# A change to a kernel

A Trainium2 kernel in raw Bass. Each change is traced through the code before it is run; then its result is given, and at the end why.

## The inputs

The reference program's inputs, by name, type and shape:

~~~text
L0_attn_x: float32 [1, 2048, 512]
L0_attn_w_qkv: float32 [512, 1536]
L0_attn_w_out: float32 [512, 512]
L0_attn_q_gain: float32 [16]
L0_ffn_gate_w: float32 [512, 8]
L0_ffn_w_gate: float32 [8, 512, 352]
L0_ffn_w_up: float32 [8, 512, 352]
L0_ffn_w_down: float32 [8, 352, 512]
L0_ffn_sw_gate: float32 [512, 704]
L0_ffn_sw_up: float32 [512, 704]
L0_ffn_sw_down: float32 [704, 512]
~~~

## The kernel

This version passes the check below. Parts that the changes do not touch are left out, as marked.

~~~python
from contextlib import ExitStack
import numpy as np
import concourse.bass as bass
import concourse.mybir as mybir
F32 = mybir.dt.float32
F32R = mybir.dt.float32r
BF16 = mybir.dt.bfloat16
I32 = mybir.dt.int32
U32 = mybir.dt.uint32
ALU = mybir.AluOpType
ACT = mybir.ActivationFunctionType
AX = mybir.AxisListType.X
P = 128
T, D = 2048, 512
NT, KC = T // P, D // P
HEADS, HD = 16, 32
HG = 4
NG = HEADS // HG
CH = 512
NC, TPC = T // CH, CH // P
E, TOPK, FH, FS = 8, 2, 352, 704
MAX_TILES = TOPK * T // P + E - 1
UNIT_EPS, LN_EPS = 1e-6, 1e-5
MASKED = -1.0e30
RSQRT_GUESS = float(0x5F3759DF)
# ... lines 26 to 56 stand in the diff
def step_of(slot):
    i = max(n for n in range(NC) if STEP_AT[n] <= slot)
    return i, slot - STEP_AT[i]
def build(nc, x, w_qkv, w_out, q_gain, gate_w, w_gate, w_up, w_down, sw_gate, sw_up, sw_down,
          rope_cos, rope_sin, numbers, out):
    with ExitStack() as ctx:
        def sem(name):
            return ctx.enter_context(nc.semaphore(name))
        BASE = -(-nc.sbuf_base // 32) * 32
        TOP = 229344
        def at(name, offset, shape, dt):
            size = int(np.prod(shape[1:])) * (2 if dt == BF16 else 4)
            assert BASE + offset + size <= TOP, (name, offset, size)
            return nc.alloc_sbuf_tensor_at(name, shape, dt, offset=BASE + offset)
        xT_h = at("xT_h", 0, [P, KC, T], F32R)
        xT_l = at("xT_l", 32768, [P, KC, T], F32R)
        k_stack = at("k_stack", 65536, [P, HG, T], F32R)
        q_stack = at("q_stack", 98304, [P, 2, HG, CH], F32R)
        v_sb = at("v_sb", 114688, [P, NT, P], F32)
        wqkv_h = at("wqkv_h", 122880, [P, KC, 3 * P], F32R)
        wqkv_l = at("wqkv_l", 129024, [P, KC, 3 * P], F32R)
# ... lines 78 to 88 stand in the diff
        sin = at("sin", 204800, [P, NC, TPC, HD // 2], F32)
        ident = at("ident", 208896, [P, P], F32)
        ident_r = at("ident_r", 206848, [P, P], F32R)
        ident_b = at("ident_b", 209408, [P, P], BF16)
        mask_b = at("mask_b", 209664, [P, P], BF16)
        ones = at("ones", 209920, [P, HD], F32)
# ... lines 95 to 97 left out
        sq_sum = at("sq_sum", 210208, [P, 2, TPC, HG], F32)
        inv_norm = at("inv_norm", 210464, [P, 2, TPC, HG], F32)
        newton = at("newton", 210592, [P, 2, TPC, HG], F32)
        shift_now = at("shift_now", 212128, [P, 2], F32)
        inv_col = at("inv_col", 210720, [P, CH // 32], F32)
        scores = ctx.enter_context(nc.psum_tensor("scores", [P, 2, 2, CH], F32))
# ... lines 104 to 109 stand in the diff
        x_loaded = [sem(f"x_loaded{n}") for n in range(4)]
        x_turned, xT_high, xT_low = sem("x_turned"), sem("xT_high"), sem("xT_low")
        w_loaded, w_high, w_low = sem("w_loaded"), sem("w_high"), sem("w_low")
        qkv_done, qkv_copied = sem("qkv_done"), sem("qkv_copied")
# ... lines 114 to 121 stand in the diff
        y_copied, y_ready = sem("y_copied"), sem("y_ready")
        y_stored = [sem(f"y_stored{n}") for n in range(2)]
        x1T_h = at("x1T_h", 0, [P, KC, T], F32R)
        x1T_l = at("x1T_l", 32768, [P, KC, T], F32R)
        x1 = at("x1", 65536, [P, NT, D], F32)
        x_res = at("x_res", 193536, [P, 4, D], F32)
        rows = at("rows", 106496, [P, 4, D], F32)
        y_raw = at("y_raw", 114688, [P, 4, NG, P], F32)
        wo_l = at("wo_l", 122880, [P, NG, D], F32R)
# ... lines 131 to 138 left out
        GATE, UP, DOWN = 0, 2 * KC * FH, 4 * KC * FH
# ... lines 140 to 145 left out
        stage = at("stage", 201728, [P, 2, D], F32)
# ... lines 147 to 155 left out
        before = at("before", R0 + 4096, [P, 2, NT, E], F32)
# ... lines 157 to 163 left out
        tiles_of = at("tiles_of", 206240, [P, E], F32)
# ... lines 165 to 232 left out
        RAW_AT = [0, KC * FH, 2 * KC * FH]
# ... lines 234 to 253 left out
        def load_y(sp, t):
            sp.dma_start(y_of(t), y_dram[:, :, t * P:(t + 1) * P].rearrange("g p t -> p g t")).then_inc(y_loaded[t % 4], 16)
            sp.dma_start(x_of(t), x_rows[t * P:(t + 1) * P, :]).then_inc(y_loaded[t % 4], 16)
        def load_piece(sp, lot, piece):
# ... lines 258 to 261 left out
            src, to = weights_of(lot)[piece], raw[:, RAW_AT[piece]:]
            if piece < 2:
                sp.dma_start(to[:, 0:KC * FH].rearrange("p (k n) -> p k n", k=KC), src.rearrange("(k p) n -> p k n", p=P)).then_inc(ffn_loaded[piece], 16)
            else:
                sp.dma_start(to[:, 0:2 * D].rearrange("p (k n) -> p k n", k=2), src[0:2 * P].rearrange("(k p) n -> p k n", p=P)).then_inc(ffn_loaded[piece], 16)
                sp.dma_start(to[0:FH - 2 * P, 2 * D:3 * D], src[2 * P:FH]).then_inc(ffn_loaded[piece], 16)
        def tail_sync(sp):
            sp.wait_ge(pv_done, SLOTS * NG)
            for n in range(2):
                sp.wait_ge(y_stored[n], 16 * NC * NG // 2)
            for t in range(TPC, NT):
# ... lines 273 to 277 left out
                if t == 2 * TPC - 1:
                    sp.wait_ge(sums_done, len(ADDING) * NG)
# ... lines 280 to 283 left out
            def store_half(t):
                sp.wait_ge(down_read, t + 1)
                sp.dma_start(half_dram[t * P:(t + 1) * P, :], stage[:, t % 2]).then_inc(half_stored[t % 2], 16)
# ... lines 287 to 314 left out
        def tail_tensor(pe):
            pe.wait_ge(wo_high, 2)
            pe.wait_ge(wo_low, 2)
            for t in range(NT):
# ... lines 319 to 322 left out
                for m, (ys, ws) in enumerate(((y_h, wo_h), (y_l, wo_h), (y_h, wo_l))):
                    for g in range(NG):
                        mm = nc.tensor.matmul(z_ps[t % 2], ys[:, t % 2, g, :], ws[:, g, :],
                                              start=(m == 0 and g == 0), stop=(m == 2 and g == NG - 1))
                mm.then_inc(projected, 1)
# ... lines 328 to 356 left out
        def pe_tile(pe, j, half, odd):
# ... lines 358 to 367 left out
            if has_last(j):
# ... lines 369 to 371 left out
                for k, (k0, kn) in enumerate(HC):
                    mm = nc.tensor.transpose(ht_ps[0:kn, k * P:(k + 1) * P], hidden[:, k0:k0 + kn], ident[:])
# ... lines 374 to 380 left out
        def pe_tile_down(pe, j):
# ... lines 382 to 386 left out
            for m, (hs, low) in enumerate(((ht_h, 0), (ht_l, 0), (ht_h, 1))):
                for k, (k0, kn) in enumerate(HC):
                    mm = nc.tensor.matmul(out_tile[:], hs[0:kn, k, :], moving(slot_before, DOWN + (low * 3 + k) * D, D, kn),
                                          start=(m == 0 and k == 0), stop=(m == 2 and k == 2))
            mm.then_inc(tile_done, 1)
        def tile_product(to, slot, first):
            for m, (xs, low) in enumerate(((xt_h, 0), (xt_l, 0), (xt_h, 1))):
                for k in range(KC):
                    mm = nc.tensor.matmul(to[:, 0:FH], xs[:, k, :], moving(slot, first + (low * KC + k) * FH, FH),
                                          start=(m == 0 and k == 0), stop=(m == 2 and k == KC - 1))
            return mm
        def turn_x_tile(pe, i, half, odd):
# ... lines 399 to 406 left out
            for k in range(KC):
                mm = nc.tensor.transpose(xt_ps[:, k * P:(k + 1) * P], x_tile[:, odd, k * P:(k + 1) * P], ident[:])
            mm.then_inc(xs_turned, 1)
        def pe_turn_x1(pe, s):
# ... lines 411 to 413 left out
            for k in range(KC):
                mm = nc.tensor.transpose(x1T_ps[s % 2][:, k * P:(k + 1) * P], x1[:, s, k * P:(k + 1) * P], ident[:])
            mm.then_inc(x1_turned, 1)
        def pe_logits(pe, s):
# ... lines 418 to 420 left out
            for m, (xs, n) in enumerate(((x1T_h, 2 * E), (x1T_l, E))):
                for k in range(KC):
                    mm = nc.tensor.matmul(logits_ps[:, first:first + n], xs[:, k, s * P:(s + 1) * P], gw_split[:, k, 0:n],
                                          start=(m == 0 and k == 0), stop=(m == 1 and k == KC - 1))
            mm.then_inc(logits_done, 1)
        def moving(slot, first, n, rows_=P):
            return ffn_w[0:rows_, bass.ds(slot, 1), first:first + n].rearrange("p a n -> p (a n)")
        def pe_shared(pe, half):
# ... lines 429 to 434 left out
            for c in range(NC + 1):
                for hc, (h0, hn) in enumerate(HC):
                    b = half * NC + c
                    if c < NC:
# ... lines 439 to 441 left out
                        for which, at_ in enumerate((GATE, UP)):
                            for m, (xs, low) in enumerate(((x1T_h, 0), (x1T_l, 0), (x1T_h, 1))):
                                for k in range(KC):
                                    mm = nc.tensor.matmul(scores[0:hn, which, n % 2, :], stationary(slot, at_, low, k, h0, hn),
# ... lines 446 to 469 left out
                    if hc == 0 and c:
# ... lines 471 to 473 left out
                        for tt in range(TPC):
# ... lines 475 to 477 left out
                            for m, (hs, low) in enumerate(((hid_h, 0), (hid_l, 0), (hid_h, 1))):
                                for k, (k0, kn) in enumerate(HC):
                                    first = DOWN + (low * 3 + k) * D
                                    mm = nc.tensor.matmul(bank[n % 2][:], hs[0:kn, k, tt * P:(tt + 1) * P], ffn_w[0:kn, slot, first:first + D],
# ... lines 482 to 519 left out
        def act_tile(act, j, half, odd):
# ... lines 521 to 525 left out
            if has_last(j):
# ... lines 527 to 530 left out
                nc.scalar.copy(ht_h[0:FH - 2 * P, 2], ht_ps[0:FH - 2 * P, 2 * P:3 * P]).then_inc(ht_high, 1)
            if has_next(j):
                act_split_x(act, j + 1, 1 - odd)
            if has_last(j):
# ... lines 535 to 540 left out
                nc.scalar.copy(y_tile[:, 1 - odd], out_tile[:]).then_inc(tile_copied, 1)
                act.wait_ge(tile_copied, j)
                act.dma_start(ys_dram[bass.ds((j - 1) * P, P), :], y_tile[:, 1 - odd]).then_inc(ys_stored[1 - odd], 16)
        def act_norm(act, c, src, done, tiles=TPC):
            act.wait_ge(ln_ready, c + 1 if done is x1_ready else NC + c + 1)
# ... lines 546 to 551 left out
        def act_shared(act, half):
            for c in range(NC):
                b = half * NC + c
                for hc, (h0, hn) in enumerate(HC):
# ... lines 556 to 567 left out
                    nc.scalar.copy(hid_h[0:hn, hc], silu[0:hn, n % 2]).then_inc(hid_high, 1)
# ... lines 569 to 578 left out
        def layernorm(n, c):
# ... lines 580 to 582 left out
            nc.vector.tensor_scalar(var_eps[:], moments[:, :, 1], LN_EPS, None, ALU.add).then_inc(ln_steps, 1)
# ... lines 584 to 596 left out
        def tail_vector(dve):
            for t in range(NT + 2):
                if t < NT:
# ... lines 600 to 604 left out
                    nc.vector.tensor_tensor(rows[:, t % 4], z_ps[t % 2], x_of(t), ALU.add).then_inc(res_added, 1)
                    dve.wait_ge(res_added, t + 1)
                    nc.vector.bn_stats(stats[:, t % TPC], rows[:, t % 4]).then_inc(ln_steps, 1)
# ... lines 608 to 625 left out
            for i in range(TPC // 2, TPC):
                t = NT - TPC + i
                nc.vector.tensor_scalar(x1[:, t], x1[:, t], moments[:, i, 0:1], rstd[:, i:i + 1],
                                        ALU.subtract, ALU.mult).then_inc(last_ready, 1)
        def dve_split_x(dve, i):
            dve.wait_ge(xt_high, i + 1)
            nc.vector.tensor_tensor(xt_l[:], xt_ps.rearrange("p (k n) -> p k n", k=KC), xt_h[:].bitcast(F32),
                                    ALU.subtract).then_inc(xt_low, 1)
        def dve_tile(dve, j, half, odd):
            if has_last(j):
# ... lines 636 to 638 left out
                nc.vector.tensor_tensor(ht_l[0:FH - 2 * P, 2], ht_ps[0:FH - 2 * P, 2 * P:3 * P],
                                        ht_h[0:FH - 2 * P, 2].bitcast(F32), ALU.subtract).then_inc(ht_low, 1)
# ... lines 641 to 652 left out
        def dve_x1T(dve, s):
            dve.wait_ge(x1T_high, s + 1)
            nc.vector.tensor_tensor(x1T_l[:, :, s * P:(s + 1) * P],
                                    x1T_ps[s % 2].rearrange("p (k n) -> p k n", k=KC),
                                    x1T_h[:, :, s * P:(s + 1) * P].bitcast(F32), ALU.subtract).then_inc(x1T_low, 1)
        def dve_shared(dve, half):
            for c in range(NC):
                b = half * NC + c
                for hc, (h0, hn) in enumerate(HC):
# ... lines 662 to 667 left out
                    nc.vector.tensor_tensor(hid_l[0:hn, hc], silu[0:hn, n % 2], hid_h[0:hn, hc].bitcast(F32), ALU.subtract).then_inc(hid_low, 1)
# ... lines 669 to 679 left out
                for tt in range(TPC):
                    n = 4 * b + tt
                    dve.wait_ge(down_done, n + 1)
                    if half == 0:
                        if n >= 2:
                            dve.wait_ge(half_stored[n % 2], 16 * (n // 2))
                        nc.vector.tensor_copy(stage[:, n % 2], bank[n % 2][:]).then_inc(down_read, 1)
                    else:
                        t = n - NT
                        nc.vector.tensor_tensor(x1[:, t], bank[n % 2][:], x1[:, t], ALU.add).then_inc(down_read, 1)
                        dve.wait_ge(down_read, n + 1)
                        nc.vector.bn_stats(stats[:, tt], x1[:, t]).then_inc(ln_steps, 1)
        def add_extras(dve, t):
            dve.wait_ge(gathered[t % 4], 32 * (t // 4 + 1))
            dve.wait_ge(half_added, t + 1)
            for k in range(TOPK):
                nc.vector.scalar_tensor_tensor(x1[:, t], extra[:, t % 4, 1 + k], weight[:, k, t:t + 1], x1[:, t],
                                               ALU.mult, ALU.add).then_inc(extras_added, 1)
# ... lines 698 to 702 left out
        step = [0]
        def done(inst):
            inst.then_inc(router_steps, 1)
            step[0] += 1
            nc.vector.wait_ge(router_steps, step[0])
        def router(dve, part):
            ve = nc.vector
# ... lines 710 to 720 left out
            elif part == 1:
# ... lines 722 to 726 left out
                for k in range(TOPK):
                    done(ve.tensor_tensor(chosen[:, k], tile_numbers[:, 0:E].unsqueeze(1).broadcast_to(wide),
                                          top_float[:, :, k:k + 1].broadcast_to(wide), ALU.is_equal))
                done(ve.tensor_tensor(chosen_b[:], chosen[:, 0], chosen[:, 1], ALU.add))
                assert step[0] == CHOSEN_STEPS
            elif part == 2:
                dve.wait_ge(counted, 1)
                done(ve.tensor_copy(total[:], counts_ps[:, NT * E:2 * NT * E].rearrange("p (t e) -> p t e", e=E)))
                src = total[:]
                for n, far in enumerate((1, 2, 4, 8)):
                    to = before[:, n % 2]
                    done(ve.tensor_copy(to[:, 0:far], src[:, 0:far]))
# ... lines 739 to 745 stand in the diff
                src = tiles_of[:]
                for n, far in enumerate((1, 2, 4)):
                    to = tile_end[:, n % 2]
                    done(ve.tensor_copy(to[:, 0:far], src[:, 0:far]))
                    done(ve.tensor_tensor(to[:, far:E], src[:, far:E], src[:, 0:E - far], ALU.add))
                    src = to
                done(ve.tensor_tensor(tile_start[:], src, tiles_of[:], ALU.subtract))
                done(ve.scalar_tensor_tensor(place[:], tile_start[:].unsqueeze(1).broadcast_to(wide), float(P), before[:, 0], ALU.mult, ALU.add))
                done(ve.tensor_tensor(place[:], place[:], counts_ps[:, 0:NT * E].rearrange("p (t e) -> p t e", e=E), ALU.add))
                for k in range(TOPK):
                    done(ve.tensor_tensor(product[:], chosen[:, k], place[:], ALU.mult))
# ... lines 757 to 778 left out
        def split_piece(pool, lot, piece):
# ... lines 780 to 782 left out
            for src, (high, low) in areas:
                one = ones[0:src.shape[0], 0:1].broadcast_to(list(src.shape))
                last = nc.gpsimd.tensor_tensor(high, src, one, ALU.mult)
            last.then_inc(ffn_high, 1)
            pool.wait_ge(ffn_high, m + 1)
            for src, (high, low) in areas:
                last = nc.gpsimd.tensor_tensor(low, src, high.bitcast(F32), ALU.subtract)
# ... lines 790 to 795 stand in the diff
            nc.gpsimd.tensor_tensor(wo_l[:], wo_raw[:], wo_h[:].bitcast(F32), ALU.subtract).then_inc(wo_low, 1)
            nc.gpsimd.tensor_tensor(gw_split[:, :, E:2 * E], gw_raw[:], gw_split[:, :, 0:E].bitcast(F32), ALU.subtract).then_inc(wo_low, 1)
        def tail_gpsimd(pool):
            for t in range(NT):
# ... lines 800 to 802 left out
                nc.gpsimd.tensor_tensor(y_l[:, t % 2], y_of(t), y_h[:, t % 2].bitcast(F32), ALU.subtract).then_inc(y_low, 1)
# ... lines 804 to 828 left out
            for t in range(NT):
# ... lines 830 to 835 left out
                nc.gpsimd.tensor_tensor(x1[:, t], x1[:, t], extra[:, t % 4, 0], ALU.add).then_inc(half_added, 1)
        x_rows = x.rearrange("b s d -> (b s) d")
        block = ctx.enter_context(nc.Block())
        def later(g):
            return not isinstance(g, int) or g > 0
# ... lines 841 to 857 left out
        def _(sp):
            for t in range(NT):
# ... lines 860 to 862 left out
                if t == 3:
                    load_w(sp, 0)
                    sp.dma_start(tile_numbers[:], numbers.rearrange("(a h) -> a h", a=1).broadcast_to([P, MAX_TILES])).then_inc(numbers_loaded, 16)
                    for to, of in ((cos, rope_cos), (sin, rope_sin)):
                        for c in range(NC):
                            sp.dma_start(to[:, c], of[c * CH:(c + 1) * CH, :].rearrange("(t p) f -> p t f", p=P)).then_inc(tables_loaded, 16)
# ... lines 869 to 890 stand in the diff
        def pe_project(g, c, tt):
            n = 4 * (NC * g + c) + tt
            if tt == 0 and c == 0:
                nc.tensor.wait_ge(w_high, g + 1)
            if later(g) or c or tt:
                nc.tensor.wait_ge(qkv_copied, n)
            tok = slice((TPC * c + tt) * P, (TPC * c + tt + 1) * P)
            for m, (xs, ws) in enumerate(((xT_h, wqkv_h), (xT_l, wqkv_h), (xT_h, wqkv_l))):
                if tt == 0 and c == 0 and m == 2:
                    nc.tensor.wait_ge(w_low, g + 1)
                for k in range(KC):
# ... lines 902 to 927 stand in the diff
                    nc.tensor.wait_ge(exp_done, 2 * n + p - 1)
                for hh in range(2):
                    h = 2 * p + hh
                    diagonal = j >= TPC * i
                    mm = nc.tensor.matmul(scores[:, p, hh, lo:CH], k_stack[0:3 * HD, h, j * P:(j + 1) * P],
                                          q_stack[0:3 * HD, i % 2, h, lo:CH], start=True, stop=not diagonal)
                    if diagonal:
                        mm = nc.tensor.matmul(scores[:, p, hh, lo:lo + P], ident_b[:], mask_b[:],
                                              start=False, stop=True)
                mm.then_inc(scores_ready, 1)
        def pe_values(g, slot):
            i, j = step_of(slot)
            n, step = SLOTS * g + slot, NC * g + i
# ... lines 941 to 943 left out
            if j == 0 and (later(g) or i):
                nc.tensor.wait_ge(y_copied, step)
            lo = max(0, (j - TPC * i) * P)
            last = TPC * (i + 1) - 1
            if slot in DIRECT:
                first = min(DIRECT & set(range(STEP_AT[i], STEP_AT[i + 1]))) == slot
                if first and (later(g) or i):
                    nc.tensor.wait_ge(sums_read, step)
# ... lines 952 to 954 left out
            for h in range(HG):
                mm = nc.tensor.matmul(y_ps[HD * h:HD * (h + 1), lo:CH],
                                      v_sb[:, j, HD * h:HD * (h + 1)], probs[:, slot % 4, h, lo:CH],
                                      start=(j == 0), stop=(j == last))
            mm.then_inc(pv_done, 1)
        def pe_sums(g, i):
            nc.tensor.wait_ge(sum_dve, added(g, STEP_AT[i + 1] - 1))
            nc.tensor.wait_ge(sum_pool, added(g, STEP_AT[i + 1] - 1))
            for h in range(HG):
                mm = nc.tensor.matmul(sums_ps[HD * h:HD * (h + 1), :], ones[:], key_sum[:, h, :], start=False, stop=False)
            mm.then_inc(sums_done, 1)
        @block.tensor
        def _(pe):
            pe.wait_ge(consts_ready, 1)
            for t in range(NT):
# ... lines 970 to 972 left out
                for k in range(KC):
                    mm = nc.tensor.transpose(scores[:, (t % 4) // 2, t % 2, k * P:(k + 1) * P],
                                             x_in[:, t % 4, k * P:(k + 1) * P], ident[:])
                mm.then_inc(x_turned, 1)
                if 0 <= t - FIRST_AFTER < TPC:
                    pe.wait_ge(xT_low, TPC)
                    pe.wait_ge(xT_high, TPC)
                    pe.wait_ge(ident_ready, 1)
# ... lines 981 to 1004 stand in the diff
        def act_copy_qkv(g, c, tt):
# ... lines 1006 to 1019 stand in the diff
            nc.scalar.activation(squares[:, :, tt], rows, ACT.Square)
# ... lines 1021 to 1033 stand in the diff
            if later(g) or i >= 2:
                nc.scalar.wait_ge(y_stored[i % 2], 16 * (NC // 2 * g + i // 2))
            nc.scalar.copy(y_norm[:, i % 2, :], y_ps[:]).then_inc(y_copied, 1)
        def act_exp(g, slot):
            i, j = step_of(slot)
            n = SLOTS * g + slot
            lo = max(0, (j - TPC * i) * P)
            if not later(g) and slot == 3:
                nc.scalar.wait_ge(zero_filled, 16)
            if not later(g) and slot == 0:
                nc.scalar.wait_ge(x_turned, NT)
            if later(g) or slot >= 4:
                nc.scalar.wait_ge(pv_done, n - 3)
                before = added(g if slot >= 4 else g - 1, (slot - 4) % SLOTS)
                if later(g) or before:
                    nc.scalar.wait_ge(sum_dve, before)
                    nc.scalar.wait_ge(sum_pool, before)
            for p in range(2):
                nc.scalar.wait_ge(scores_ready, 2 * n + p + 1)
                nc.scalar.activation(probs[:, slot % 4, 2 * p:2 * p + 2, lo:CH], scores[:, p, :, lo:CH], ACT.Exp,
                                     bias=shift_now[:, p:p + 1]).then_inc(exp_done, 1)
        @block.scalar
        def _(act):
            for t in range(NT):
                act.wait_ge(x_turned, t + 1)
                nc.scalar.copy(xT_h[:, :, t * P:(t + 1) * P],
# ... lines 1060 to 1068 stand in the diff
                else:
                    act.wait_ge(exp_done, 2 * SLOTS * g)
                nc.scalar.copy(shift_now[:], shift[:, bass.ds(2 * g, 2)]).then_inc(shift_copied, 1)
                act.wait_ge(shift_copied, g + 1)
                for slot in range(SLOTS):
                    act_exp(g, slot)
                    if slot in STEP_AT and (slot or later(g)):
                        i = STEP_AT.index(slot)
                        act_copy_y(g if i else g - 1, (i - 1) % NC)
# ... lines 1078 to 1084 stand in the diff
        def dve_split_w(g):
            nc.vector.wait_ge(w_loaded, 48 * (g + 1))
            if later(g):
                nc.vector.wait_ge(qkv_done, 16 * g)
            nc.vector.tensor_copy(wqkv_h[:], wqkv_raw[:]).then_inc(w_high, 1)
        def dve_rsqrt(out, work, arg, ready, steps):
            n = steps
            for do in range(2):
                if do == 0:
                    nc.vector.tensor_scalar(out.bitcast(I32), arg.bitcast(I32), 1, None, ALU.arith_shift_right).then_inc(ready, 1)
                else:
                    nc.vector.tensor_scalar(out.bitcast(I32), out.bitcast(I32), -1.0, RSQRT_GUESS, ALU.mult, ALU.add).then_inc(ready, 1)
                n += 1
                nc.vector.wait_ge(ready, n)
            for _ in range(3):
                nc.vector.scalar_tensor_tensor(work, out, -0.5, out, ALU.mult, ALU.mult).then_inc(ready, 1)
                nc.vector.wait_ge(ready, n + 1)
                nc.vector.tensor_tensor(work, work, arg, ALU.mult).then_inc(ready, 1)
                nc.vector.wait_ge(ready, n + 2)
                nc.vector.scalar_tensor_tensor(out, work, 1.5, out, ALU.add, ALU.mult).then_inc(ready, 1)
                nc.vector.wait_ge(ready, n + 3)
                n += 3
        def dve_norms(g, c):
            C = NC * g + c
            nc.vector.wait_ge(qkv_copied, 4 * (C + 1))
            nc.vector.tensor_reduce(sq_sum[:], squares[:], AX, ALU.add).then_inc(norm_steps, 1)
            nc.vector.wait_ge(norm_steps, 13 * C + 1)
            nc.vector.tensor_scalar(sq_sum[:], sq_sum[:], UNIT_EPS, None, ALU.add).then_inc(norm_steps, 1)
            nc.vector.wait_ge(norm_steps, 13 * C + 2)
            if later(g) or c:
                nc.vector.wait_ge(normed, C)
            dve_rsqrt(inv_norm[:], newton[:], sq_sum[:], norm_steps, 13 * C + 2)
            nc.vector.tensor_tensor(inv_norm[:, 0], inv_norm[:, 0],
# ... lines 1118 to 1130 stand in the diff
            engine.tensor_tensor(prod[:, 0], first, cs, ALU.mult)
            engine.tensor_tensor(prod[:, 1], second, sn, ALU.mult)
            engine.tensor_tensor(prod[:, 2], first, sn, ALU.mult)
            engine.tensor_tensor(prod[:, 3], second, cs, ALU.mult).then_inc(products, 1)
# ... lines 1135 to 1161 stand in the diff
            lo = max(0, (j - TPC * i) * P)
            nc.vector.wait_ge(exp_done, 2 * n + 2)
            if later(g) or added(g, slot) > 1:
                nc.vector.wait_ge(sum_dve, added(g, slot) - 1)
            if slot == first_added(i):
                if later(g) or i > ADDING[0]:
                    nc.vector.wait_ge(sums_done, sums_before(g, i))
                nc.vector.tensor_copy(key_sum[:, 0:3, :], probs[:, slot % 4, 0:3, :]).then_inc(sum_dve, 1)
            else:
                nc.vector.tensor_tensor(key_sum[:, 0:3, lo:CH], key_sum[:, 0:3, lo:CH], probs[:, slot % 4, 0:3, lo:CH],
                                        ALU.add).then_inc(sum_dve, 1)
        def dve_outputs(g, i):
            step = NC * g + i
            nc.vector.wait_ge(pv_done, SLOTS * g + STEP_AT[i + 1])
            if later(g) or i:
                nc.vector.wait_ge(y_ready, step)
            nc.vector.transpose(inv_sum[:], sums_ps[:]).then_inc(sums_read, 1)
            nc.vector.wait_ge(sums_read, step + 1)
            nc.vector.reciprocal(inv_col[:], inv_sum[:].rearrange("p (b n) -> p b n", n=32)[:, :, 0]).then_inc(sums_inverted, 1)
            nc.vector.wait_ge(sums_inverted, 2 * step + 1)
            nc.vector.transpose(inv_sum[:], inv_col[:].unsqueeze(2).broadcast_to([P, CH // 32, 32])).then_inc(sums_inverted, 1)
            nc.vector.wait_ge(sums_inverted, 2 * step + 2)
            nc.vector.wait_ge(y_copied, step + 1)
            nc.vector.tensor_tensor(y_norm[:, i % 2, :], y_norm[:, i % 2, :], inv_sum[:], ALU.mult).then_inc(y_ready, 1)
        @block.vector
        def _(dve):
            dve.wait_ge(consts_ready, 1)
            nc.vector.tensor_copy(ident_r[:], ident[:]).then_inc(ident_ready, 1)
            for t in range(NT):
                dve.wait_ge(xT_high, t + 1)
                nc.vector.tensor_tensor(xT_l[:, :, t * P:(t + 1) * P],
                                        scores[:, (t % 4) // 2, t % 2, :].rearrange("p (k n) -> p k n", k=KC),
                                        xT_h[:, :, t * P:(t + 1) * P].bitcast(F32), ALU.subtract).then_inc(xT_low, 1)
                if t == 3:
                    dve_split_w(0)
                if t == NORM_AFTER:
# ... lines 1198 to 1201 left out
                    dve.wait_ge(shift_steps, 2)
                    pairs = gain_abs[:].rearrange("p (a b) -> p a b", b=2)
                    nc.vector.tensor_tensor(shift[:], pairs[:, :, 0], pairs[:, :, 1], ALU.max).then_inc(shift_steps, 1)
                    dve.wait_ge(shift_steps, 3)
                    nc.vector.tensor_scalar(shift[:], shift[:], EXP_SAFE, 0.0, ALU.subtract, ALU.max).then_inc(shift_steps, 1)
# ... lines 1207 to 1222 stand in the diff
                    if slot not in DIRECT:
                        dve_add_keys(g, slot)
# ... lines 1225 to 1232 stand in the diff
            dve_outputs(NG - 1, NC - 1)
            tail_vector(dve)
        def pool_split_w(g):
            nc.gpsimd.wait_ge(w_high, g + 1)
            nc.gpsimd.tensor_tensor(wqkv_l[:], wqkv_raw[:], wqkv_h[:].bitcast(F32), ALU.subtract).then_inc(w_low, 1)
        def pool_rotate(g, c):
            rotate(nc.gpsimd, 1, NC * g + c, c, k_products, k_roped)
        def pool_add_keys(g, slot):
            i, j = step_of(slot)
            n = SLOTS * g + slot
# ... lines 1243 to 1249 left out
            if slot == first_added(i):
                nc.gpsimd.tensor_tensor(key_sum[:, 3, :], new, ones[:, 0:1].broadcast_to([P, CH]), ALU.mult).then_inc(sum_pool, 1)
            else:
                nc.gpsimd.tensor_tensor(key_sum[:, 3, lo:CH], key_sum[:, 3, lo:CH], new, ALU.add).then_inc(sum_pool, 1)
# ... lines 1254 to 1305 left out
~~~

## The check

Each version is built for the chip and then run in the instruction-level simulator with its race detector on. The run must end, and the outputs must be finite and agree with the reference within bounds. A version can fail by a data race, a semaphore race, a deadlock, NaN or inf, wrong values, a read of memory that it has not written, or a refusal by the build. The simulator fills memory that was never written with NaN and refuses most reads of bytes that still belong to an earlier tile. The race detector takes semaphore waits and drains, with what follows from them, as order. Queue order serves between TensorE's matmuls and transposes, except in the row-tile case below; on another engine it does not order a compute instruction's write after an earlier compute instruction's read, whatever the distance. It also counts as data races, when nothing orders them, two engines on one PSUM bank and 32-partition quadrant, reads included; two matmuls from different row tiles of one tiling mode into one bank and quadrant; and two Pool instructions in which different Q7 cores both read or both write the same 16 partitions, the cores being counted from each operand's start partition. A wait on an engine's compute instruction covers its earlier compute instructions. Most reads of SBUF or PSUM bytes last written under another tensor's name are refused, padding included.

## Change 1, to the kernel above

~~~diff
--- before.py
+++ after.py
@@ -26,31 +26,32 @@
 EXP_SAFE = 80.0
 STEP_AT = [0, 4, 12, 24, 40]
 SLOTS = STEP_AT[-1]
-PROJECT_AT = {(2, 0): 0, (2, 1): 1, (2, 2): 3, (2, 3): 4,
+PROJECT_AT = {(2, 0): 1, (2, 1): 2, (2, 2): 3, (2, 3): 4,
               (3, 0): 7, (3, 1): 9, (3, 2): 10, (3, 3): 11,
               (0, 0): 25, (0, 1): 26, (0, 2): 27, (0, 3): 28,
               (1, 0): 32, (1, 1): 32, (1, 2): 34, (1, 3): 35}
-NORMALISE_AT = {(2, 0): 4, (2, 1): 5, (2, 2): 7,
-                (3, 0): 11, (3, 1): 13, (3, 2): 15,
-                (0, 0): 29, (0, 1): 30, (0, 2): 30,
-                (1, 0): 36, (1, 1): 37, (1, 2): 39}
-TURN_AT = {(2, 0): 8, (2, 1): 9, (2, 2): 10, (2, 3): 11,
-           (3, 0): 17, (3, 1): 18, (3, 2): 19, (3, 3): 20,
-           (0, 0): 32, (0, 1): 33, (0, 2): 34, (0, 3): 35,
-           (1, 0): 0, (1, 1): 1, (1, 2): 2, (1, 3): 3}
+NORMALISE_AT = {(2, 0): 5, (2, 1): 6,
+                (3, 0): 11, (3, 1): 13,
+                (0, 0): 29, (0, 1): 30,
+                (1, 0): 36, (1, 1): 37}
+TURN_AT = {(2, 0): 8, (2, 1): 9,
+           (3, 0): 15, (3, 1): 16,
+           (0, 0): 31, (0, 1): 32,
+           (1, 0): 38, (1, 1): 39}
+LOAD_W_AT = 18
 SPLIT_W_AT = 22
 SPLIT_WO_AT = 26
 DIRECT = set(range(STEP_AT[1])) | {4, 5, 6, 10, 11, 14, 15, 23, 28, 29, 30, 36, 38, 39}
 ADDING = [i for i in range(NC) if any(n not in DIRECT for n in range(STEP_AT[i], STEP_AT[i + 1]))]
-NORM_AFTER, SPLIT_AFTER = 7, 11
+NORM_AFTER = 7
 FIRST_AFTER = 5
-LATE_AT = {(False, 2, 1): 0}
 def first_added(i):
     return min(n for n in range(STEP_AT[i], STEP_AT[i + 1]) if n not in DIRECT)
 def work_at(table, slot, g):
+    if table is TURN_AT and isinstance(g, int) and g == 0 and slot == 0:
+        for which in range(2):
+            yield 0, 1, which
     for (c, part), at in table.items():
-        if isinstance(g, int) and g == 0 and c in (1, 2) and at < 4 and table is not NORMALISE_AT:
-            at = LATE_AT.get((table is TURN_AT, c, part), at)
         ahead = c < 2 and slot >= STEP_AT[3]
         if at == slot and (not isinstance(g, int) or g + ahead < NG):
             yield g + ahead, c, part
@@ -78,11 +79,14 @@
         probs = at("probs", 135168, [P, 4, HG, CH], F32)
         x_in = at("x_in", 135168, [P, 4, D], F32)
         key_sum = at("key_sum", 167936, [P, HG, CH], F32)
-        qk = at("qk", 176128, [P, 2, TPC, HG, HD], F32)
+        qk_even = at("qk_even", 176128, [P, 2, TPC, HG, HD], F32)
+        qk_odd = at("qk_odd", 192512, [P, 2, TPC, HG, HD], F32)
+        qk = [qk_even, qk_odd]
         squares = at("squares", 180224, [P, 2, TPC, HG, HD], F32)
         rope_prod = at("rope_prod", 180224, [P, 2, 4, TPC, HG // 2, HD // 2], F32)
         wqkv_raw = at("wqkv_raw", 176128, [P, KC, 3 * P], F32)
-        split = at("split", 184320, [P, 2, TPC, HG, 3, HD], F32R)
+        turned_h = at("turned_h", 184320, [P, 2, CH], F32R)
+        turned_l = at("turned_l", 188416, [P, 2, CH], F32R)
         y_norm = at("y_norm", 196608, [P, 2, CH], F32)
         inv_sum = at("inv_sum", 200704, [P, CH], F32)
         cos = at("cos", 202752, [P, NC, TPC, HD // 2], F32)
@@ -104,6 +108,7 @@
         bank = [ctx.enter_context(nc.psum_tensor(f"bank{n}", [P, CH], F32)) for n in range(4)]
         y_ps, sums_ps, qkv_ps, turn_ps = bank
         y_dram = nc.dram_tensor("y_scratch", [NG, P, T], F32, kind="Internal").ap()
+        turn_dram = nc.dram_tensor("turn_scratch", [NC, 2, 2, P, CH], F32, kind="Internal").ap()
         consts_ready, ident_ready, mask_filled = sem("consts_ready"), sem("ident_ready"), sem("mask_filled")
         tables_loaded = sem("tables_loaded")
         shift_steps, shift_copied = sem("shift_steps"), sem("shift_copied")
@@ -114,8 +119,9 @@
         norm_steps, inv_normed, sums_inverted = sem("norm_steps"), sem("inv_normed"), sem("sums_inverted")
         normed = sem("normed")
         q_products, k_products, q_roped, k_roped = sem("q_products"), sem("k_products"), sem("q_roped"), sem("k_roped")
-        split_high, split_low = sem("split_high"), sem("split_low")
-        turned, q_ready, k_ready = sem("turned"), sem("q_ready"), sem("k_ready")
+        turned, turn_high, turn_low = sem("turned"), sem("turn_high"), sem("turn_low")
+        turn_stored = [sem(f"turn_stored{n}") for n in range(2)]
+        q_stacked, k_stacked = sem("q_stacked"), sem("k_stacked")
         scores_ready, exp_done, pv_done = sem("scores_ready"), sem("exp_done"), sem("pv_done")
         sum_dve, sum_pool = sem("sum_dve"), sem("sum_pool")
         sums_done, sums_read = sem("sums_done"), sem("sums_read")
@@ -739,7 +745,7 @@
                     done(ve.tensor_tensor(to[:, far:NT], src[:, far:NT], src[:, 0:NT - far], ALU.add))
                     src = to
                 done(ve.tensor_tensor(before[:, 0], before[:, 1], total[:], ALU.subtract))
-                done(ve.tensor_scalar(tiles_of[:], before[:, 1, NT - 1], P - 1.0, None, ALU.add))
+                done(ve.tensor_scalar(tiles_of[:], before[:, 1, NT - 1], 1.0, P - 1.0, ALU.max, ALU.add))
                 done(ve.tensor_copy(tiles_int[:], tiles_of[:]))
                 done(ve.tensor_scalar(tiles_int[:], tiles_int[:], 7, None, ALU.arith_shift_right))
                 done(ve.tensor_copy(tiles_of[:], tiles_int[:]))
@@ -790,6 +796,8 @@
             last.then_inc(ffn_low, 1)
         def pool_split_wo(pool):
             pool.wait_ge(wo_loaded, 32)
+            for which in range(2):
+                pool.wait_ge(turn_stored[which], 32 * NC * NG)
             nc.gpsimd.tensor_tensor(wo_h[:], wo_raw[:], ones[:, 0:1].unsqueeze(2).broadcast_to([P, NG, D]), ALU.mult).then_inc(wo_high, 1)
             nc.gpsimd.tensor_tensor(gw_split[:, :, 0:E], gw_raw[:], ones[:, 0:1].unsqueeze(2).broadcast_to([P, KC, E]), ALU.mult).then_inc(wo_high, 1)
             pool.wait_ge(wo_high, 2)
@@ -869,22 +877,49 @@
                     sp.dma_start(gain[:], q_gain.rearrange("(a h) -> a h", a=1).broadcast_to([P, HEADS])).then_inc(tables_loaded, 16)
             sp.wait_ge(zero_made, 1)
             sp.dma_start(xs_dram.rearrange("(j p) d -> p j d", p=P), zeros[:].unsqueeze(1).broadcast_to([P, MAX_TILES, D])).then_inc(zero_filled, 16)
+            def stack(g, c, which):
+                C = NC * g + c
+                n = 2 * C + which
+                stacked, to = ((q_stacked, q_stack[:, c % 2]), (k_stacked, k_stack[:, :, c * CH:(c + 1) * CH]))[which]
+                parts = ((0, 0, 1), (0, 1, 0))[which]
+                sp.wait_ge(turn_high, n + 1)
+                sp.dma_start(turn_dram[c, which, 0], turned_h[:, which].bitcast(F32)).then_inc(turn_stored[which], 16)
+                sp.wait_ge(turn_low, n + 1)
+                sp.dma_start(turn_dram[c, which, 1], turned_l[:, which].bitcast(F32)).then_inc(turn_stored[which], 16)
+                if C:
+                    sp.wait_ge(stacked, 48 * C)
+                if which and g:
+                    sp.wait_ge(scores_ready, 2 * (SLOTS * (g - 1) + STEP_AT[3] + TPC * (c + 1)))
+                if not which and (g or c >= 2):
+                    there = g if c >= 2 else g - 1
+                    sp.wait_ge(scores_ready, 2 * (SLOTS * there + STEP_AT[(c - 2) % 4 + 1]))
+                sp.wait_ge(turn_stored[which], 32 * (C + 1))
+                for s, part in enumerate(parts):
+                    sp.dma_start(to[s * HD:(s + 1) * HD].bitcast(F32),
+                                 turn_dram[c, which, part].rearrange("(h d) n -> d h n", d=HD)).then_inc(stacked, 16)
+            def store_y(g, i):
+                step = NC * g + i
+                sp.wait_ge(y_ready, step + 1)
+                sp.dma_start(y_dram[g, :, i * CH:(i + 1) * CH], y_norm[:, i % 2, :]).then_inc(y_stored[i % 2], 16)
             def group(g):
-                for i in range(NC):
-                    if i == 2:
-                        sp.wait_ge(split_high, 4 * g + 4)
-                        sp.wait_ge(split_low, 2 * (4 * g + 4))
+                for slot in range(SLOTS):
+                    for gg, c, which in work_at(TURN_AT, slot, g):
+                        stack(gg, c, which)
+                    if slot in STEP_AT and slot:
+                        store_y(g, STEP_AT.index(slot) - 1)
+                    if slot == LOAD_W_AT:
+                        sp.wait_ge(turned, 2 * (4 * g + 4))
                         if has_following(g):
                             load_w(sp, g + 1)
                         else:
                             sp.dma_start(wo_raw[:], w_out.rearrange("(g p) n -> p g n", p=P)).then_inc(wo_loaded, 16)
                             sp.dma_start(gw_raw[:], gate_w.rearrange("(k p) n -> p k n", p=P)).then_inc(wo_loaded, 16)
-                            sp.wait_ge(y_stored[0], 16 * (NC * g + i) // 2)
+                            sp.wait_ge(y_stored[0], 16 * (NC * g + 2) // 2)
                             for t in range(TPC):
                                 load_y(sp, t)
-                    step = NC * g + i
-                    sp.wait_ge(y_ready, step + 1)
-                    sp.dma_start(y_dram[g, :, i * CH:(i + 1) * CH], y_norm[:, i % 2, :]).then_inc(y_stored[i % 2], 16)
+                store_y(g, NC - 1)
+            for which in range(2):
+                stack(0, 0, which)
             for g in range(NG):
                 group(g)
             tail_sync(sp)
@@ -902,26 +937,25 @@
                     mm = nc.tensor.matmul(qkv_ps[:, 0:3 * P], xs[:, k, tok], ws[:, k, :],
                                           start=(m == 0 and k == 0), stop=(m == 2 and k == KC - 1))
             mm.then_inc(qkv_done, 1)
-        def pe_turn(g, c, h, which):
+        def pe_turn(g, c, which):
             C = NC * g + c
-            if h == 0 and which:
-                nc.tensor.wait_ge(split_high, C + 1)
-                nc.tensor.wait_ge(split_low, 2 * (C + 1))
-            if not which:
-                nc.tensor.wait_ge(k_ready, 4 * C + h + 1)
-            elif later(g) or c or h:
-                nc.tensor.wait_ge(q_ready, 4 * C + h)
+            if which == 0:
+                nc.tensor.wait_ge(q_roped, 2 * (C + 1))
+            else:
+                nc.tensor.wait_ge(k_roped, 2 * (C + 1))
+            if later(g) or c or which:
+                nc.tensor.wait_ge(turn_low, 2 * C + which)
             for tt in range(TPC):
-                mm = nc.tensor.matmul(turn_ps[0:3 * HD, tt * P:(tt + 1) * P],
-                                      split[:, which, tt, h, :, :].rearrange("p s d -> p (s d)"), ident_r[:],
-                                      start=True, stop=True)
+                mm = nc.tensor.transpose(turn_ps[:, tt * P:(tt + 1) * P],
+                                         qk[c % 2][:, which, tt].rearrange("p h d -> p (h d)"), ident[:])
             mm.then_inc(turned, 1)
         def pe_scores(g, slot):
             i, j = step_of(slot)
             n = SLOTS * g + slot
             if j == 0:
-                nc.tensor.wait_ge(q_ready, 4 * (NC * g + i + 1))
-                nc.tensor.wait_ge(k_ready, 4 * (NC * g + i + 1))
+                nc.tensor.wait_ge(q_stacked, 48 * (NC * g + i + 1))
+            if j == TPC * i:
+                nc.tensor.wait_ge(k_stacked, 48 * (NC * g + i + 1))
             lo = max(0, (j - TPC * i) * P)
             for p in range(2):
                 if later(g) or slot:
@@ -981,24 +1015,19 @@
                     pe_project(0, 0, t - FIRST_AFTER)
             pe.wait_ge(xT_low, NT)
             pe.wait_ge(xT_high, NT)
-            for h in range(HG):
-                pe_turn(0, 0, h, 1)
-                pe_turn(0, 0, h, 0)
-                pe_project(0, 1, h)
+            for which in range(2):
+                pe_turn(0, 0, which)
+            for tt in range(TPC):
+                pe_project(0, 1, tt)
             def group(g):
                 for slot in range(SLOTS):
                     pe_scores(g, slot)
                     for work in work_at(PROJECT_AT, slot, g):
                         pe_project(*work)
-                    turns = list(work_at(TURN_AT, slot, g))
-                    for n, work in enumerate(turns):
-                        pe_turn(*work, 1)
-                        if n + 1 < len(turns):
-                            pe_turn(*work, 0)
+                    for work in work_at(TURN_AT, slot, g):
+                        pe_turn(*work)
                     if slot or later(g):
                         pe_values(g if slot else g - 1, (slot - 1) % SLOTS)
-                    for work in turns[-1:]:
-                        pe_turn(*work, 0)
             each_group(pe, group)
             pe_values(NG - 1, SLOTS - 1)
             tail_tensor(pe)
@@ -1006,14 +1035,13 @@
             C = NC * g + c
             n = 4 * C + tt
             nc.scalar.wait_ge(qkv_done, n + 1)
-            if tt == 0 and (later(g) or c):
-                nc.scalar.wait_ge(split_high, C)
-                nc.scalar.wait_ge(split_low, 2 * C)
+            if tt == 0 and (later(g) or c >= 2):
+                nc.scalar.wait_ge(turned, 2 * (C - 1))
             if tt == 0 and c == 0:
                 nc.scalar.wait_ge(w_high, g + 1)
                 nc.scalar.wait_ge(w_low, g + 1)
             rows = qkv_ps[:, 0:2 * P].rearrange("p (w h d) -> p w h d", w=2, h=HG)
-            nc.scalar.copy(qk[:, :, tt], rows)
+            nc.scalar.copy(qk[c % 2][:, :, tt], rows)
             if tt == 0 and (later(g) or c):
                 nc.scalar.wait_ge(q_roped, 2 * C)
                 nc.scalar.wait_ge(k_roped, 2 * C)
@@ -1021,13 +1049,12 @@
             if later(g):
                 nc.scalar.wait_ge(pv_done, SLOTS * (g - 1) + STEP_AT[3] + 4 * c + tt + 1)
             nc.scalar.copy(v_sb[:, TPC * c + tt, :], qkv_ps[:, 2 * P:3 * P]).then_inc(qkv_copied, 1)
-        def act_copy_q(g, c, h):
+        def act_turn_high(g, c, which):
             C = NC * g + c
-            nc.scalar.wait_ge(turned, 8 * C + 2 * h + 2)
-            if h == 0 and (later(g) or c >= 2):
-                there = g if c >= 2 else g - 1
-                nc.scalar.wait_ge(scores_ready, 2 * (SLOTS * there + STEP_AT[(c - 2) % 4 + 1]))
-            nc.scalar.copy(q_stack[0:3 * HD, c % 2, h, :], turn_ps[0:3 * HD, :]).then_inc(q_ready, 1)
+            nc.scalar.wait_ge(turned, 2 * C + which + 1)
+            if later(g) or c:
+                nc.scalar.wait_ge(turn_stored[which], 32 * C)
+            nc.scalar.copy(turned_h[:, which], turn_ps[:]).then_inc(turn_high, 1)
         def act_copy_y(g, i):
             step = NC * g + i
             nc.scalar.wait_ge(pv_done, SLOTS * g + STEP_AT[i + 1])
@@ -1060,9 +1087,10 @@
                                scores[:, (t % 4) // 2, t % 2, :].rearrange("p (k n) -> p k n", k=KC)).then_inc(xT_high, 1)
                 if 0 <= t - FIRST_AFTER < TPC:
                     act_copy_qkv(0, 0, t - FIRST_AFTER)
-            for h in range(HG):
-                act_copy_q(0, 0, h)
-                act_copy_qkv(0, 1, h)
+            for which in range(2):
+                act_turn_high(0, 0, which)
+            for tt in range(TPC):
+                act_copy_qkv(0, 1, tt)
             def group(g):
                 if not later(g):
                     nc.scalar.wait_ge(shift_steps, 5)
@@ -1078,7 +1106,7 @@
                     for work in work_at(PROJECT_AT, slot, g):
                         act_copy_qkv(*work)
                     for work in work_at(TURN_AT, slot, g):
-                        act_copy_q(*work)
+                        act_turn_high(*work)
             each_group(act, group)
             act_copy_y(NG - 1, NC - 1)
             tail_scalar(act)
@@ -1118,13 +1146,13 @@
                                     gain[:, bass.ds(HG * g, HG)].unsqueeze(1).broadcast_to([P, TPC, HG]),
                                     ALU.mult).then_inc(inv_normed, 1)
             nc.vector.wait_ge(inv_normed, C + 1)
-            rows = qk[:].rearrange("p w t h d -> p (w t h) d")
+            rows = qk[c % 2][:].rearrange("p w t h d -> p (w t h) d")
             nc.vector.tensor_tensor(rows, rows, inv_norm[:].rearrange("p w t h -> p (w t h)").unsqueeze(2)
                                     .broadcast_to([P, 2 * TPC * HG, HD]), ALU.mult).then_inc(normed, 1)
             rotate(nc.vector, 0, C, c, q_products, q_roped)
         def rotate(engine, which, C, c, products, done):
             half, shape = HD // 2, [P, TPC, HG // 2, HD // 2]
-            even, prod = qk[:, which, :, 0::2, :], rope_prod[:, which]
+            even, prod = qk[c % 2][:, which, :, 0::2, :], rope_prod[:, which]
             first, second = even[:, :, :, 0:half], even[:, :, :, half:HD]
             cs, sn = [table[:, c].unsqueeze(2).broadcast_to(shape) for table in (cos, sin)]
             engine.wait_ge(normed, C + 1)
@@ -1135,27 +1163,11 @@
             engine.wait_ge(products, C + 1)
             engine.tensor_tensor(first, prod[:, 0], prod[:, 1], ALU.subtract).then_inc(done, 1)
             engine.tensor_tensor(second, prod[:, 2], prod[:, 3], ALU.add).then_inc(done, 1)
-        def dve_split(g, c):
-            C = NC * g + c
-            nc.vector.wait_ge(q_roped, 2 * (C + 1))
-            nc.vector.wait_ge(k_roped, 2 * (C + 1))
-            if later(g) or c:
-                nc.vector.wait_ge(turned, 8 * C)
-            rows = [qk[:, w].rearrange("p t h d -> p (t h) d") for w in range(2)]
-            parts = [split[:, w].rearrange("p t h s d -> p (t h) s d") for w in range(2)]
-            twice = [r.unsqueeze(2).broadcast_to([P, TPC * HG, 2, HD]) for r in rows]
-            nc.vector.tensor_copy(parts[0][:, :, 0:2, :], twice[0])
-            nc.vector.tensor_copy(parts[1][:, :, 0::2, :], twice[1]).then_inc(split_high, 1)
-            nc.vector.wait_ge(split_high, C + 1)
-            for w, low in ((0, 2), (1, 1)):
-                nc.vector.tensor_tensor(parts[w][:, :, low, :], rows[w], parts[w][:, :, 0, :].bitcast(F32),
-                                        ALU.subtract).then_inc(split_low, 1)
-        def dve_copy_k(g, c, h):
-            C = NC * g + c
-            nc.vector.wait_ge(turned, 8 * C + 2 * h + 1)
-            if later(g) and h == 0:
-                nc.vector.wait_ge(scores_ready, 2 * (SLOTS * (g - 1) + STEP_AT[3] + TPC * (c + 1)))
-            nc.vector.tensor_copy(k_stack[0:3 * HD, h, c * CH:(c + 1) * CH], turn_ps[0:3 * HD, :]).then_inc(k_ready, 1)
+        def dve_turn_low(g, c, which):
+            n = 2 * (NC * g + c) + which
+            nc.vector.wait_ge(turn_high, n + 1)
+            nc.vector.tensor_tensor(turned_l[:, which], turn_ps[:], turned_h[:, which].bitcast(F32),
+                                    ALU.subtract).then_inc(turn_low, 1)
         def dve_add_keys(g, slot):
             i, j = step_of(slot)
             n = SLOTS * g + slot
@@ -1207,16 +1219,13 @@
                     dve.wait_ge(shift_steps, 4)
                     nc.vector.tensor_scalar(shift[:], shift[:], -1.0, None, ALU.mult).then_inc(shift_steps, 1)
                     dve_norms(0, 0)
-                if t == SPLIT_AFTER:
-                    dve_split(0, 0)
-            for h in range(HG):
-                dve_copy_k(0, 0, h)
+            for which in range(2):
+                dve_turn_low(0, 0, which)
             dve_norms(0, 1)
-            dve_split(0, 1)
             def group(g):
                 for slot in range(SLOTS):
                     for work in work_at(TURN_AT, slot, g):
-                        dve_copy_k(*work)
+                        dve_turn_low(*work)
                     if slot in STEP_AT and (slot or later(g)):
                         i = STEP_AT.index(slot)
                         dve_outputs(g if i else g - 1, (i - 1) % NC)
@@ -1225,8 +1234,6 @@
                     for gg, c, stage in work_at(NORMALISE_AT, slot, g):
                         if stage == 0:
                             dve_norms(gg, c)
-                        if stage == 2:
-                            dve_split(gg, c)
                     if slot == SPLIT_W_AT and has_following(g):
                         dve_split_w(g + 1)
             each_group(dve, group)
~~~

### Trace

1. Hunks in order.
- Tables: `PROJECT_AT` chunk 2 moves to slots 1 to 4. `NORMALISE_AT` loses stage 2. `TURN_AT` has two parts per chunk, with chunk 1 at 38/39 for the next group. `LOAD_W_AT = 18` is new, and `work_at` yields (0,1,which) at slot 0 of group 0.
- SBUF: `qk_even`, `qk_odd`, `turned_h`, `turned_l` replace `qk` and `split`.
- DRAM: `turn_dram`. Semaphores: `turn_high`, `turn_low`, two `turn_stored`, `q_stacked`, `k_stacked`.
- Router: `tiles_of` is max(count,1)+127.
- Pool: `pool_split_wo` waits on `turn_stored`.
- SP: `stack`, `store_y`, and a per-slot loop.
- PE: `pe_turn` is an fp32 transpose of all heads; `pe_scores` has new waits; the prologue is altered.
- ACT: `act_copy_qkv` uses `qk[c % 2]`; `act_turn_high` replaces `act_copy_q`.
- DVE: `dve_turn_low` replaces `dve_split` and `dve_copy_k`.

2. Space. `qk_even` holds 2*4*4*32*4 = 4096 B, so 176128 to 180224. `rope_prod` ends at 184320. `turned_h` is 184320 to 188416, `turned_l` 188416 to 192512, `qk_odd` 192512 to 196608, where `y_norm` starts. All lies in the old `qk` and `split` bytes. `wqkv_raw` (6144 B, ending at 182272) covers `qk_even` and part of `squares`, not `qk_odd`.

3. Does `load_w` overwrite live bytes? SP waits `turned >= 2*(4g+4)`, hence all four chunks of g. Each `pe_turn` waits `q_roped` or `k_roped`, so `rope_prod` users are finished too. For chunk 0 of g+1 at slot 25, ACT waits `w_high` and `w_low` before writing `qk_even`. Ordered both ways.

4. Reuse of the two `qk` buffers. ACT writes chunk C over C-2 after `turned >= 2*(C-1)`, exactly the count when both parts of C-2 are transposed. C=2 needs 2; C=4 needs 6, chunk 2 done. C=0 and 1 have no predecessor. `squares` is still guarded by `q_roped` and `k_roped` at 2C.

5. `turn_ps`. PE writes part n, ACT reads after `turned >= n+1`, DVE reads after `turn_high >= n+1`, and PE rewrites after `turn_low >= n`. The two readers of the bank are serialized. DVE takes one PSUM input and one SBUF input, both from partition 0; output is SBUF. The transpose takes F32 input and F32 `ident` into an F32 bank, as `x_in` does; `consts_ready` precedes it.

6. `turned_h` and `turned_l` against their stores. ACT waits `turn_stored[which] >= 32*C`, both stores of C-1. DVE follows through `turn_high`. Could a store of C help fill that count? It is issued only after `turn_high` for C, later than this wait, so the count is exact.

7. `turn_dram` is reused every group. Is a store to [c, which] ordered after the previous group's three reads? The wait `stacked >= 48*C` comes after the stores, which looks late. However, SP already waited `48*(C-1)` in the preceding stack of that `which`, covering chunks through C-2, hence C-4. The reads in turn follow `turn_stored >= 32*(C+1)`, the complete sum. The Trainium skill's DMA page makes the full completion count the only evidence that data landed; these waits use full counts.

8. Do `q_stacked` counts mix chunks? Chunk C's three DMAs are issued after `48*C`, so 48*(C+1) means all three of C. PE waits 48*(4g+i+1): q at j=0, k at j=4i. The k slots are 0, 8, 20 and 36; earlier j use earlier chunks.

9. Write after read of the stacks. k chunk c, g>0: scores through slot 24+4(c+1) of the previous group, the last reads of that chunk (27 for c=0, 39 for c=3). q: c=2 waits 4 slots, c=3 waits 12, c=0 waits 24 of the previous group, c=1 waits 40. All are the end of the step that used that half.

10. Operand meaning. "(h d) n -> d h n" puts each head's 32 rows on 32 partitions. q parts are (high, high, low), k parts (high, low, high), giving hh+hl+lh as before. Rows 0:96 are all written. Both DMA sides are F32, so SP casts nothing; the values were already rounded when ACT and DVE wrote F32R. Whether the builder demands an F32R-typed producer for a matmul operand is a thing the Trainium skill does not say. It remains a risk.

11. Deadlock at slots 38/39? SP in `stack(g+1,1,0)` waits for scores through slot 39. PE at 38 transposes part 0 and proceeds; `scores(39)` needs exp(38). Its part-1 turn needs `turn_low` from DVE slot 38, which needs ACT's `turn_high` after exp(38). ACT waits `turn_stored` only for chunk 0, already issued by SP. No cycle.

12. Startup. PE, ACT and DVE handle chunk 0's two parts before the groups, and SP stacks them. `scores(0)` then passes. Chunk 1 is projected before the group; DVE runs `dve_norms(0,1)`, then slot 0's turn. SP stacks chunk 1 in slot 0, before PE needs q at slot 4.

13. Middle trip. Chunk 2: projected 1 to 4, normalised 5, stage 1 at 6, turned 8/9, q wanted at 12. Chunk 3: projected by 11, normalised 11, turned 15/16, wanted at 24. Next chunk 0: projected 25 to 28, normalised 29, turned 31/32. At slot 28 the v copy wants 28 values; PE issues `values(27)` after the projection without waiting for that copy. The Pool block that calls `pool_rotate` is left out.

14. SP's stores. `store_y` 0, 1, 2 fall at slots 4, 12, 24, and 3 at the end. `act_copy_y(g,2)` needs store 0, issued at slot 4; copy 3 needs store 1. At slot 18 of the last group `y_stored[0] >= 16*(2g+1)` is store 0. No stack ahead of these depends on them.

15. Last group. `pool_split_wo` waits 32*16 = 512 on each `turn_stored`; the sixteenth stack is at slot 15/16, before slot 26. It also implies the last `qk_odd` transposes. Addresses of `wo_raw`, `wo_h`, `gw_split` and the first `x_of` are left out.

16. Removed waits: `split_high`/`split_low` in ACT and SP are replaced by `turned`; `q_ready`/`k_ready` by `turn_low` and the stacked counts. No printed line still names them.

17. Router. An empty expert now takes one tile. With E=8 and 4096 rows, seven used experts give at most 32+6 tiles plus one, 39 = `MAX_TILES`. `max` then `add` is a valid pair with two immediates.

18. Weighing. No fault was found. The riskiest new access is the `turn_dram` round trip into `k_stack`, closed by `sp.wait_ge(turn_stored[which], 32 * (C + 1))` and `48 * C`. What remains is a possible refusal over F32R operands filled by an F32 DMA, and the unseen addresses. The forecast is a pass.

Verdict before the run: it passes the check (chance of passing: 77 in 100).

### Result

The version passed the check. It also gave the right result on a Trainium2 chip.

## Why change 1 passed

A near version deadlocked:

~~~text
DeadlockException: Deadlock detected!
simulate(): machine quiescent with 45 timeline(s) still parked — deadlock:
  core 0 I-11783: parked on SemWait { wait: SyncWait { sync_type: semaphore, id: 121, ant_name: Some("normed"), wait_mode: sem_ge_imm, wait_value: Some(2), wait_reg: None }, receive_overhead_ns: 35 }
  core 0 I-208: parked on SemWait { wait: SyncWait { sync_type: semaphore, id: 127, ant_name: Some("turn_high"), wait_mode: sem_ge_imm, wait_value: Some(2), wait_reg: None }, receive_overhead_ns: 0 }
[cut]
~~~

From that version to this one (the hunks that bear on the fault; 5 others are left out):

~~~diff
--- before.py
+++ after.py
@@ -80,5 +80,7 @@
         x_in = at("x_in", 135168, [P, 4, D], F32)
         key_sum = at("key_sum", 167936, [P, HG, CH], F32)
-        qk = at("qk", 176128, [P, 2, TPC, HG, HD], F32)
+        qk_even = at("qk_even", 176128, [P, 2, TPC, HG, HD], F32)
+        qk_odd = at("qk_odd", 192512, [P, 2, TPC, HG, HD], F32)
+        qk = [qk_even, qk_odd]
         squares = at("squares", 180224, [P, 2, TPC, HG, HD], F32)
         rope_prod = at("rope_prod", 180224, [P, 2, 4, TPC, HG // 2, HD // 2], F32)
@@ -1016,6 +1018,6 @@
             for which in range(2):
                 pe_turn(0, 0, which)
-                for tt in range(2 * which, 2 * which + 2):
-                    pe_project(0, 1, tt)
+            for tt in range(TPC):
+                pe_project(0, 1, tt)
             def group(g):
                 for slot in range(SLOTS):
@@ -1034,11 +1036,11 @@
             n = 4 * C + tt
             nc.scalar.wait_ge(qkv_done, n + 1)
-            if tt == 0 and (later(g) or c):
-                nc.scalar.wait_ge(turned, 2 * C)
+            if tt == 0 and (later(g) or c >= 2):
+                nc.scalar.wait_ge(turned, 2 * (C - 1))
             if tt == 0 and c == 0:
                 nc.scalar.wait_ge(w_high, g + 1)
                 nc.scalar.wait_ge(w_low, g + 1)
             rows = qkv_ps[:, 0:2 * P].rearrange("p (w h d) -> p w h d", w=2, h=HG)
-            nc.scalar.copy(qk[:, :, tt], rows)
+            nc.scalar.copy(qk[c % 2][:, :, tt], rows)
             if tt == 0 and (later(g) or c):
                 nc.scalar.wait_ge(q_roped, 2 * C)
@@ -1088,6 +1090,6 @@
             for which in range(2):
                 act_turn_high(0, 0, which)
-                for tt in range(2 * which, 2 * which + 2):
-                    act_copy_qkv(0, 1, tt)
+            for tt in range(TPC):
+                act_copy_qkv(0, 1, tt)
             def group(g):
                 if not later(g):
~~~

The place most easily broken is the prologue around chunk 1. The rule comes from the code: each queue runs in order, so a wait must not need work queued behind something that waits on it.

In the near version ACT does `act_turn_high(0, 0, 0)`, then `act_copy_qkv(0, 1, 0)`, whose wait was `turned, 2 * C` = 2. PE had done `pe_turn(0, 0, 0)` and `pe_project(0, 1, 0)`. `pe_project(0, 1, 1)` waits for `qkv_copied` >= 5, which only that ACT copy supplies. The second increment of `turned` comes from `pe_turn(0, 0, 1)`, queued behind that projection. The cycle is closed.

The message fits. `turn_high` never reaches 2; the parked waiter is DVE's `dve_turn_low(0, 0, 1)` or SP's `stack(0, 0, 1)`. `normed` never reaches 2, likely the Pool rotation of chunk 1.

Here both `pe_turn` calls precede all four projections. Chunk 1 also lands in `qk_odd`, so `if tt == 0 and (later(g) or c >= 2)` skips its wait, and chunk C waits only for 2*(C-1), both turns of chunk C-2. By the code either change alone breaks this cycle; neither alone was run.

The trace in hindsight. The forecast was right. One figure is off by one: step 9 says "through slot 24+4(c+1)", but 24+4(c+1) is the number of slots waited for, so the last slot covered is 23+4(c+1), as the step's own 27 and 39 show; its conclusion holds. Step 4 decided most: it recounts 2 for C=2 and 6 for C=4, and sees that chunks 0 and 1 need no wait. Step 12 places both turns of chunk 0 before the groups, but never follows `qkv_copied` between PE and ACT in the prologue, where the near version stopped; step 11 tests a cycle only at slots 38/39. For these DMAs out of the internal `turn_dram`, the pass settles step 10's doubt about an F32 DMA filling F32R operands, for the build and on the chip. Steps 13 and 15 leaned on left-out lines, the Pool block and the addresses of `wo_raw`, `wo_h`, `gw_split` and the first `x_of`; the pass shows no fault there.

To carry over. When a buffer-reuse wait is added to a copy that also frees the producer's PSUM bank, check on the producer's queue that the awaited increment comes before the next instruction needing that copy, in the prologue as well as in the loop.
